# A change to a kernel

A Trainium2 kernel in raw Bass. Each change is traced through the code before it is run; then its result is given, and at the end why.

## The inputs

From the reference program:

~~~python
kernel_name = 'mk_dlrm_tower_d1_rec_r8_18cb6b'
~~~

The reference program's inputs, by name, type and shape:

~~~text
dense_ctx: float32 [2048, 16]
ids: int32 [2048, 32]
tbl_0: float32 [125000, 16]
tbl_1: float32 [12500, 16]
tbl_2: float32 [1000, 16]
tbl_3: float32 [1000, 16]
tbl_4: float32 [12500, 16]
tbl_5: float32 [1250, 16]
tbl_6: float32 [125000, 16]
tbl_7: float32 [12500, 16]
tbl_8: float32 [1000, 16]
tbl_9: float32 [1250, 16]
tbl_10: float32 [1250, 16]
tbl_11: float32 [1000, 16]
tbl_12: float32 [1250, 16]
tbl_13: float32 [1250, 16]
tbl_14: float32 [1250, 16]
tbl_15: float32 [125000, 16]
tbl_16: float32 [1000, 16]
tbl_17: float32 [125000, 16]
tbl_18: float32 [1250, 16]
tbl_19: float32 [12500, 16]
tbl_20: float32 [12500, 16]
tbl_21: float32 [1000, 16]
tbl_22: float32 [1000, 16]
tbl_23: float32 [12500, 16]
tbl_24: float32 [125000, 16]
tbl_25: float32 [12500, 16]
tbl_26: float32 [1250, 16]
tbl_27: float32 [1250, 16]
tbl_28: float32 [1000, 16]
tbl_29: float32 [125000, 16]
tbl_30: float32 [1000, 16]
tbl_31: float32 [12500, 16]
W_top1: float32 [208, 512]
b_top1: float32 [512]
W_top2: float32 [512, 256]
b_top2: float32 [256]
W_top3: float32 [256, 1]
L0_rec_W0: float32 [32, 32, 64]
L0_rec_W1: float32 [32, 64, 64]
L0_rec_W2: float32 [32, 64, 64]
~~~

## The kernel

This version passes the check below.

~~~python
from contextlib import ExitStack
import concourse.bass as bass
import numpy as np
from concourse import mybir
FP32 = mybir.dt.float32
F32R = mybir.dt.float32r
I32 = mybir.dt.int32
U32 = mybir.dt.uint32
ACT = mybir.ActivationFunctionType
ALU = mybir.AluOpType
B, M, D, K = 2048, 32, 16, 64
NB = 128
BT = B // NB
BLK = 512
BLOCKS = B * D // BLK
PAIRS = BLOCKS // 2
H1, H2, ND = 512, 256, 16
ST = 5
FOLD = 128 * ST
GT = 4
UNITS = BLOCKS * GT
OFF = 6
LAST = UNITS + OFF
KEPT = 10
PARTS = [(1, 32, 96), (0, 0, 32), (0, 96, 128)]
BUFS = 2
TURN_AT = (0, 1)
SUMS_AT = {(1, 0): 0, (2, 0): 1, (3, 2): 2, (4, 0): 3, (4, 3): 4}
L0_AT = {(3, 1): 0, (3, 3): 1, (4, 2): 2, (5, 0): 3, (5, 2): 4}
PIECES = 9
GROUPS = [(0, 4), (4, 4), (8, 4), (12, 2), (14, 1), (15, 1)]
def pieces_at():
    at = {}
    for g, (first, tiles) in enumerate(GROUPS[:-1]):
        start = 16 * (first + tiles - 1) + 31
        for q in range(PIECES):
            if g < 3:
                at[start + 8 * (q // 2) + 2 * (q % 2), 2] = (g, q)
            elif g == 3:
                at[start + 2 + 2 * q, 2] = (g, q)
            else:
                at[start + 3 + q // 3, 1 + q % 3] = (g, q)
    return at
PIECES_AT = pieces_at()
def next_pair(n):
    return (n // 8 + 1, n % 8) if n // 8 + 1 < PAIRS else (None, None)
def tower(nc, dense, ids, tables, w_top1, b_top1, w_top2, b_top2, w_top3, w0, w1, w2,
          sel_sums, sel_fold, identity, x0_rows, out):
    with ExitStack() as ctx:
        def sb(name, shape, dt=FP32):
            return ctx.enter_context(nc.sbuf_tensor(name, shape, dt))
        def pb(name, shape):
            return ctx.enter_context(nc.psum_tensor(name, shape, FP32))
        def sem(name):
            return ctx.enter_context(nc.semaphore(name))
        ident = sb("ident", [128, 128])
        ident_r = sb("ident_r", [128, 128], F32R)
        sums = sb("sums", [128, ST, 128], F32R)
        u = sb("u", [128, ST, K])
        wk = {1: sb("w1s", [128, 16, K]), 2: sb("w2s", [128, 16, K])}
        wt_a = sb("wt_a", [128, H1])
        wt_b = sb("wt_b", [K + ND + 1, H1])
        wt2 = sb("wt2", [128, H1 // 128, H2])
        wt3 = sb("wt3", [128, H2 // 128])
        bt2 = sb("bt2", [128, H2 // 128])
        idx = sb("idx", [128, BT, M], I32)
        emb = [sb(f"emb{i}", [128, M, D]) for i in range(2)]
        parts = sb("parts", [128, D, 2, M], F32R)
        x0 = [sb(f"x0_{i}", [128, BLK], F32R) for i in range(2)]
        sq = [sb(f"sq{i}", [128, 2, BLK]) for i in range(2)]
        fields = sb("fields", [M, 2, BLK])
        prod = sb("prod", [128, 2 * BUFS, GT, BLK])
        kept = sb("kept", [128, KEPT, GT, BLK])
        zin = sb("zin", [128, 6, BLK])
        x3y = sb("x3y", [128, 4, BLK])
        x3 = x3y[0:K, :, :]
        y = x3y[96:97, :, :].rearrange("p a b -> p (a b)")
        z12 = sb("z12", [128, 2, 4 * NB])
        z3d = sb("z3d", [K + ND + 1, B])
        h1 = sb("h1", [128, H1 // 128, 4 * NB])
        h2 = sb("h2", [128, H2 // 128, 4 * NB])
        flat = prod[:, :, :, :].rearrange("p a b n -> p (a b n)")
        fold = flat[:, 0:8 * FOLD].rearrange("p (a c) -> p a c", c=FOLD)
        at = 8 * FOLD
        w0_in = flat[:, at:at + 8 * K].rearrange("p (a c) -> p a c", c=K)
        at += 8 * K
        sums_raw = flat[:, at:at + ST * 128].rearrange("p (a c) -> p a c", c=128)
        at += ST * 128
        dense_in = flat[:, at:at + BT * (ND + 1)].rearrange("p (a c) -> p a c", c=ND + 1)
        xp = {1: pb("xp1", [128, BLK]), 2: pb("xp2", [128, BLK])}
        accs = pb("accs", [128, 2, BLK])
        acc0 = pb("acc0", [128, BLK])
        wide = pb("wide", [128, 2, BLK])
        exch = pb("exch", [128, BLK])
        s_ids0 = sem("ids_first_loaded")
        s_ids = sem("ids_loaded")
        s_const = sem("consts_loaded")
        s_w0 = sem("w0_loaded")
        s_w12 = sem("w12_loaded")
        s_wtop = sem("wtop_loaded")
        s_gather = [sem(f"gathered{i}") for i in range(2)]
        s_sel = sem("selectors_ready")
        s_ones = sem("ones_ready")
        s_dtr = sem("dense_transposed")
        s_dt = sem("dense_t_ready")
        s_fold = sem("fold_done")
        s_u = sem("u_ready")
        s_high = sem("high_ready")
        s_low = sem("low_ready")
        s_wide = sem("wide_ready")
        s_took = sem("wide_taken")
        s_l0 = sem("l0_tile_done")
        s_stored = sem("fields_stored")
        s_kept = [sem(f"rows_kept{i}") for i in range(KEPT)]
        s_prod = {1: sem("prod1_ready"), 2: sem("prod2_ready")}
        s_unit = sem("unit_done")
        s_x = {1: sem("x1_ready"), 2: sem("x2_ready")}
        s_xz = {1: sem("x1_taken"), 2: sem("x2_taken"), 3: sem("x3_taken")}
        s_zp = sem("z12_pair_added")
        s_zt = sem("z12_folding")
        s_z12 = sem("z12_ready")
        s_z3p = sem("z3_pair_added")
        s_z3t = sem("z3_folding")
        s_z3 = sem("z3_ready")
        s_ev = sem("event_ready")
        s_taken = sem("event_taken")
        s_out = sem("out_stored")
        block = ctx.enter_context(nc.Block())
        @block.sync
        def _(sp):
            sp.dma_start(idx[:, 0, :], ids[0:NB, :]).then_inc(s_ids0, 16)
            sp.dma_start(ident[:, :], identity).then_inc(s_const, 16)
            sp.dma_start(dense_in[:, :, 0:ND], dense.rearrange("(t p) f -> p t f", p=NB)).then_inc(s_const, 16)
            sp.dma_start(sums_raw[:, :, :], sel_sums).then_inc(s_const, 16)
            sp.dma_start(idx[:, 1:BT, :], ids[NB:B, :].rearrange("(t p) f -> p t f", p=NB)).then_inc(s_ids, 16)
            for l, w in ((1, w1), (2, w2)):
                for lo, r in ((0, 0), (32, 1), (64, 1), (96, 0)):
                    sp.dma_start(wk[l][lo:lo + 32, :, :],
                                 w.rearrange("(r t) h k -> r h t k", r=2)[r, lo % 64:lo % 64 + 32])\
                        .then_inc(s_w12, 16)
            sp.dma_start(wt_a[:, :], w_top1[0:2 * K, :]).then_inc(s_wtop, 16)
            sp.dma_start(wt_b[0:K + ND, :], w_top1[2 * K:3 * K + ND, :]).then_inc(s_wtop, 16)
            sp.dma_start(wt_b[K + ND:K + ND + 1, :], b_top1.rearrange("(a n) -> a n", a=1)).then_inc(s_wtop, 16)
            sp.dma_start(wt2[:, :, :], w_top2.rearrange("(k p) n -> p k n", p=128)).then_inc(s_wtop, 16)
            sp.dma_start(wt3[:, :], w_top3.rearrange("(k p) n -> p (k n)", p=128),
                         allow_slow_non_contiguous=True).then_inc(s_wtop, 16)
            sp.dma_start(bt2[:, :], b_top2.rearrange("(k p) -> p k", p=128),
                         allow_slow_non_contiguous=True).then_inc(s_wtop, 16)
            def store_fields(p):
                sp.wait_ge(s_took, 6 * p + 2)
                sp.dma_start(x0_rows[p].rearrange("j m n -> m j n"), fields[:, :, :]).then_inc(s_stored, 16)
            def keep_rows(n):
                s, g = n // 4, n % 4
                if n >= KEPT:
                    sp.wait_ge(s_prod[2], n - KEPT + 1)
                for r, lo, hi in PARTS:
                    row = 16 * r + GT * g
                    sp.dma_start(
                        kept[lo:hi, n % KEPT, :, :].rearrange("p a n -> p (a n)"),
                        x0_rows[s // 2, s % 2:s % 2 + 1, row:row + GT, :].rearrange("j m n -> j (m n)")
                        .to_broadcast([hi - lo, GT * BLK])).then_inc(s_kept[n % KEPT], 16)
            store_fields(0)
            for n in range(UNITS):
                if n % 8 == 6 and n // 8 + 1 < PAIRS:
                    store_fields(n // 8 + 1)
                if n % 8 == 0:
                    sp.wait_ge(s_stored, 16 * (n // 8 + 1))
                keep_rows(n)
            for g, (first, tiles) in enumerate(GROUPS):
                sp.wait_ge(s_taken, 7 * (g + 1))
                c = slice(first * NB, (first + tiles) * NB)
                sp.dma_start(out.rearrange("b one -> one b")[:, c], y[:, c]).then_inc(s_out, 16)
            sp.wait_ge(s_out, 16 * len(GROUPS))
        @block.gpsimd
        def _(pool):
            def gather(t, lo, hi):
                if lo == 0 and t >= 2:
                    pool.wait_ge(s_high, t - 1)
                    pool.wait_ge(s_low, t - 1)
                for m in range(lo, hi):
                    pool.indirect_dma_start(
                        emb[t % 2][:, m, :], None, tables[m],
                        bass.IndirectOffsetOnAxis(ap=idx[:, t, m:m + 1].bitcast(U32), axis=0)
                    ).then_inc(s_gather[t % 2], 16)
            def z12_pair(pair):
                a = 2 * (pair % 3)
                pool.wait_ge(s_xz[1], 2 * pair + 2)
                pool.wait_ge(s_xz[2], 2 * pair + 2)
                pool.tensor_tensor(zin[:, a, :], zin[:, a, :], zin[:, a + 1, :], ALU.add).then_inc(s_zp, 1)
            def z12_fold(t):
                a, b = 2 * (2 * t % 3), 2 * ((2 * t + 1) % 3)
                pool.wait_ge(s_zp, 2 * t + 2)
                pool.tensor_tensor(zin[:, a, :], zin[:, a, :], zin[:, b, :], ALU.add).then_inc(s_zt, 1)
                pool.wait_ge(s_zt, 2 * t + 1)
                pool.tensor_tensor(zin[:, a, 0:2 * NB], zin[:, a, 0:2 * NB], zin[:, a, 2 * NB:4 * NB],
                                   ALU.add).then_inc(s_zt, 1)
                pool.wait_ge(s_zt, 2 * t + 2)
                g = [i for i, (first, tiles) in enumerate(GROUPS) if first <= t < first + tiles][0]
                c = (t - GROUPS[g][0]) * NB
                if g >= 2:
                    pool.wait_ge(s_ev, 7 * (g - 2) + 4)
                pool.tensor_tensor(z12[:, g % 2, c:c + NB], zin[:, a, 0:NB], zin[:, a, NB:2 * NB],
                                   ALU.add).then_inc(s_z12, 1)
            def z3_pair(pair):
                a = 2 * (pair % 2)
                pool.wait_ge(s_xz[3], 2 * pair + 2)
                pool.tensor_tensor(x3[:, a, :], x3[:, a, :], x3[:, a + 1, :], ALU.add).then_inc(s_z3p, 1)
            def z3_fold(t):
                pool.wait_ge(s_z3p, 2 * t + 2)
                pool.tensor_tensor(x3[:, 0, :], x3[:, 0, :], x3[:, 2, :], ALU.add).then_inc(s_z3t, 1)
                pool.wait_ge(s_z3t, 2 * t + 1)
                pool.tensor_tensor(x3[:, 0, 0:2 * NB], x3[:, 0, 0:2 * NB], x3[:, 0, 2 * NB:4 * NB],
                                   ALU.add).then_inc(s_z3t, 1)
                pool.wait_ge(s_z3t, 2 * t + 2)
                pool.tensor_tensor(z3d[0:K, t * NB:(t + 1) * NB], x3[:, 0, 0:NB], x3[:, 0, NB:2 * NB],
                                   ALU.add).then_inc(s_z3, 1)
            pool.memset(dense_in[:, :, ND:ND + 1], 1.0).then_inc(s_ones, 1)
            pool.wait_ge(s_ids0, 16)
            gather(0, 0, M)
            pool.wait_ge(s_ids, 16)
            gather(1, 0, M)
            for s in range(BLOCKS + 1):
                t, quarter = (s + 2) // 4, (s + 2) % 4
                if t + 2 < BT:
                    if s == 0:
                        gather(2, 0, M // 2)
                    gather(t + 2, quarter * M // 4, (quarter + 1) * M // 4)
                if s < BLOCKS and s % 2:
                    z12_pair(s // 2)
                if s < BLOCKS and s % 4 == 3:
                    z12_fold(s // 4)
                if s > 0 and (s - 1) % 2:
                    z3_pair((s - 1) // 2)
                if s > 0 and (s - 1) % 4 == 3:
                    z3_fold((s - 1) // 4)
        @block.scalar
        def _(act):
            act.dma_start(w0_in[:, :, :], w0.rearrange("m h k -> (m h) k").rearrange("(a p) k -> p a k", p=128))\
                .then_inc(s_w0, 16)
            act.dma_start(fold[:, :, :], sel_fold).then_inc(s_w0, 16)
            def split_high(t):
                act.wait_ge(s_gather[t % 2], 16 * M * (t // 2 + 1))
                nc.scalar.copy(parts[:, :, 0, :], emb[t % 2][:, :, :].rearrange("p m d -> p d m"))\
                    .then_inc(s_high, 1)
            def take_x0(p):
                act.wait_ge(s_wide, 6 * p + 1)
                nc.scalar.copy(x0[p % 2][:, :], wide[:, 0, :]).then_inc(s_took, 1)
            def square(p, t):
                k = ST * p + t
                if k >= 2:
                    act.wait_ge(s_l0, k - 1)
                act.wait_ge(s_wide, 6 * p + 2 + t)
                if t == 0:
                    if p:
                        act.wait_ge(s_stored, 16 * p)
                    nc.scalar.copy(fields[:, :, :], wide[0:M, :, :])
                nc.scalar.activation(sq[k % 2][:, :, :], wide[:, :, :], ACT.Square).then_inc(s_took, 1)
            def take_x1(s):
                j = s % 2
                act.wait_ge(s_l0, ST * (s // 2 + 1))
                if s:
                    act.wait_ge(s_prod[1], 4 * s)
                src = acc0[64 * j:64 * j + 64, :]
                nc.scalar.activation(xp[1][0:64, :], src, ACT.Relu)
                nc.scalar.activation(xp[1][64:128, :], src, ACT.Relu).then_inc(s_x[1], 1)
                if s >= 6:
                    act.wait_ge(s_z12, (s - 6) // 4 + 1)
                nc.scalar.activation(zin[0:64, s % 6, :], src, ACT.Relu).then_inc(s_xz[1], 1)
            def take_x2(s):
                act.wait_ge(s_unit, 4 * s + 4)
                if s:
                    act.wait_ge(s_prod[2], 4 * s)
                src = accs[0:64, s % 2, :]
                nc.scalar.activation(xp[2][0:64, :], src, ACT.Relu)
                nc.scalar.activation(xp[2][64:128, :], src, ACT.Relu).then_inc(s_x[2], 1)
                if s >= 6:
                    act.wait_ge(s_z12, (s - 6) // 4 + 1)
                nc.scalar.activation(zin[64:128, s % 6, :], src, ACT.Relu).then_inc(s_xz[2], 1)
            def take_x3(s):
                act.wait_ge(s_unit, 4 * s + 4 + OFF)
                if s >= 4:
                    act.wait_ge(s_z3, s // 4)
                nc.scalar.activation(x3[:, s % 4, :], accs[64:128, s % 2, :], ACT.Relu).then_inc(s_xz[3], 1)
            def take_event(g, e):
                first, tiles = GROUPS[g]
                n = tiles * NB
                act.wait_ge(s_ev, 7 * g + e + 1)
                if e < 4:
                    nc.scalar.activation(h1[:, e, 0:n], exch[:, 0:n], ACT.Relu).then_inc(s_taken, 1)
                elif e < 6:
                    nc.scalar.activation(h2[:, e - 4, 0:n], exch[:, 0:n], ACT.Relu,
                                         bias=bt2[:, e - 4:e - 3]).then_inc(s_taken, 1)
                else:
                    nc.scalar.copy(y[:, first * NB:first * NB + n], exch[0:1, 0:n]).then_inc(s_taken, 1)
            act.wait_ge(s_fold, 1)
            nc.scalar.copy(u[:, :, :], exch[:, 0:ST * K].rearrange("p (t k) -> p t k", k=K)).then_inc(s_u, 1)
            split_high(0)
            take_x0(0)
            for t in range(ST):
                square(0, t)
            take_x1(0)
            act.wait_ge(s_wtop, 16 * 6)
            for n in range(LAST):
                p, o = next_pair(n)
                for i in range(GT):
                    if n % 16 == 4 and i == 1 and n // 16 + 1 < BT:
                        split_high(n // 16 + 1)
                    if n % 4 == (OFF - 1) % 4 and i == 0 and 0 <= n - OFF + 1 < UNITS:
                        take_x2((n - OFF + 1) // 4)
                    if n % 4 == (OFF + 4) % 4 and i == 0 and n >= OFF + 4:
                        take_x3((n - OFF - 4) // 4)
                    if p and (o, i) == TURN_AT:
                        take_x0(p)
                    if p and (o, i) in SUMS_AT:
                        square(p, SUMS_AT[o, i])
                    if n % 4 == 2 and i == 2 and n + 2 < UNITS:
                        take_x1((n + 2) // 4)
                    if (n, i) in PIECES_AT:
                        g, q = PIECES_AT[n, i]
                        if q < 4 or q == 8:
                            take_event(g, min(q, 6))
                        elif q % 2:
                            take_event(g, 4 + (q - 4) // 2)
            take_x3(BLOCKS - 1)
            for e in range(7):
                take_event(len(GROUPS) - 1, e)
        @block.vector
        def _(dve):
            dve.wait_ge(s_const, 16 * 3)
            nc.vector.tensor_copy(sums[:, :, :], sums_raw[:, :, :]).then_inc(s_sel, 1)
            nc.vector.tensor_copy(ident_r[:, :], ident[:, :]).then_inc(s_sel, 1)
            dve.wait_ge(s_dtr, 1)
            for c, bank in enumerate((wide[:, 0, :], wide[:, 1, :], xp[1][:, :], xp[2][:, :])):
                nc.vector.tensor_copy(z3d[K:K + ND + 1, c * BLK:(c + 1) * BLK], bank[0:ND + 1, :])\
                    .then_inc(s_dt, 1)
            def split_low(t):
                dve.wait_ge(s_high, t + 1)
                nc.vector.tensor_tensor(parts[:, :, 1, :], emb[t % 2][:, :, :].rearrange("p m d -> p d m"),
                                        parts[:, :, 0, :].bitcast(FP32), ALU.subtract).then_inc(s_low, 1)
            def products(layer, n, q):
                if q % 4 == 0:
                    dve.wait_ge(s_x[layer], q // 4 + 1)
                if layer == 1:
                    dve.wait_ge(s_kept[q % KEPT], 48 * (q // KEPT + 1))
                if n >= BUFS:
                    dve.wait_ge(s_unit, n - BUFS + 1)
                nc.vector.tensor_tensor(prod[:, BUFS * (layer - 1) + n % BUFS, :, :], kept[:, q % KEPT, :, :],
                                        xp[layer][:, :].unsqueeze(1).to_broadcast([128, GT, BLK]),
                                        ALU.mult).then_inc(s_prod[layer], 1)
            split_low(0)
            for n in range(LAST):
                if n < UNITS:
                    products(1, n, n)
                if n >= OFF:
                    products(2, n, n - OFF)
                if n % 16 == 6 and n // 16 + 1 < BT:
                    split_low(n // 16 + 1)
        @block.tensor
        def _(pe):
            mm = nc.tensor.matmul
            def turn(p):
                if p % 2 == 0:
                    pe.wait_ge(s_low, p // 2 + 1)
                if p:
                    pe.wait_ge(s_took, 6 * p)
                for i in range(4):
                    d = 8 * (p % 2) + 2 * i
                    last = mm(wide[:, 0, i * NB:(i + 1) * NB],
                              parts[:, d:d + 2, :, :].rearrange("p j a m -> p (j a m)"), ident_r[:, :],
                              start=True, stop=True)
                last.then_inc(s_wide, 1)
            def sum_fields(p, t):
                pe.wait_ge(s_took, 6 * p + 1 + t)
                for j in range(2):
                    last = mm(wide[:, j, :], sums[64 * j:64 * j + 64, t, :], x0[p % 2][64 * j:64 * j + 64, :],
                              start=True, stop=True)
                last.then_inc(s_wide, 1)
            def l0_tile(p, t):
                k = ST * p + t
                pe.wait_ge(s_took, 6 * p + 2 + t)
                if t == 0 and p:
                    pe.wait_ge(s_xz[1], 2 * p)
                for j in range(2):
                    last = mm(acc0[64 * j:64 * j + 64, :], u[:, t, :], sq[k % 2][:, j, :],
                              start=t == 0, stop=t == ST - 1)
                last.then_inc(s_l0, 1)
            def contract(layer, n, q, i):
                t = GT * (q % 4) + i
                s = q // 4
                if i == 0:
                    pe.wait_ge(s_prod[layer], q + 1)
                if t == 0 and s >= 2:
                    pe.wait_ge(s_xz[layer + 1], s - 1)
                return mm(accs[64 * (layer - 1):64 * layer, s % 2, :], wk[layer][:, t, :],
                          prod[:, BUFS * (layer - 1) + n % BUFS, i, :], start=t == 0, stop=t == 15)
            def piece(g, q):
                first, tiles = GROUPS[g]
                n = tiles * NB
                if q < 4 or q % 2 == 0:
                    e = 7 * g + (q if q < 4 else q // 2 + 2)
                    if e:
                        pe.wait_ge(s_taken, e)
                if q < 4:
                    if q == 0:
                        pe.wait_ge(s_z12, first + tiles)
                        pe.wait_ge(s_z3, first + tiles)
                    c = slice(q * 128, (q + 1) * 128)
                    mm(exch[:, 0:n], wt_a[:, c], z12[:, g % 2, 0:n], start=True, stop=False)
                    mm(exch[:, 0:n], wt_b[:, c], z3d[:, first * NB:first * NB + n],
                       start=False, stop=True).then_inc(s_ev, 1)
                elif q < 8:
                    j = (q - 4) // 2
                    for k in (0, 1) if q % 2 == 0 else (2, 3):
                        last = mm(exch[:, 0:n], wt2[:, k, j * 128:(j + 1) * 128], h1[:, k, 0:n],
                                  start=k == 0, stop=k == 3)
                    if q % 2:
                        last.then_inc(s_ev, 1)
                else:
                    for k in range(2):
                        last = mm(exch[0:1, 0:n], wt3[:, k:k + 1], h2[:, k, 0:n], start=k == 0, stop=k == 1)
                    last.then_inc(s_ev, 1)
            pe.wait_ge(s_const, 16 * 3)
            pe.wait_ge(s_ones, 1)
            banks = (wide[:, 0, :], wide[:, 1, :], xp[1][:, :], xp[2][:, :])
            for b in range(BT):
                last = nc.tensor.transpose(banks[b // 4][0:ND + 1, b % 4 * NB:(b % 4 + 1) * NB],
                                           dense_in[:, b, :], ident[:, :])
            last.then_inc(s_dtr, 1)
            pe.wait_ge(s_w0, 16 * 2)
            for t in range(ST):
                for a in range(8):
                    last = mm(exch[:, t * K:(t + 1) * K], fold[:, a, t * 128:(t + 1) * 128], w0_in[:, a, :],
                              start=a == 0, stop=a == 7)
            last.then_inc(s_fold, 1)
            pe.wait_ge(s_sel, 2)
            pe.wait_ge(s_dt, 4)
            turn(0)
            pe.wait_ge(s_u, 1)
            for t in range(ST):
                sum_fields(0, t)
                if t:
                    l0_tile(0, t - 1)
            l0_tile(0, ST - 1)
            pe.wait_ge(s_w12, 16 * 8)
            pe.wait_ge(s_wtop, 16 * 6)
            for n in range(LAST):
                p, o = next_pair(n)
                for i in range(GT):
                    if n < UNITS:
                        last = contract(1, n, n, i)
                    if n >= OFF:
                        last = contract(2, n, n - OFF, i)
                    if i == GT - 1:
                        last.then_inc(s_unit, 1)
                    if p and (o, i) == TURN_AT:
                        turn(p)
                    if p and (o, i) in SUMS_AT:
                        sum_fields(p, SUMS_AT[o, i])
                    if p and (o, i) in L0_AT:
                        l0_tile(p, L0_AT[o, i])
                    if (n, i) in PIECES_AT:
                        piece(*PIECES_AT[n, i])
            for q in range(PIECES):
                piece(len(GROUPS) - 1, q)
def kernel(**inputs):
    import numpy as _np
    import concourse.bacc as _bacc
    from concourse import mybir as _mybir
    from concourse.bass_utils import run_bass_kernel_spmd as _run
    nc = _bacc.Bacc("TRN2", target_bir_lowering=False, num_devices=1)
    arrays = {}
    def dram(name, a):
        a = _np.ascontiguousarray(a)
        arrays[f"in_{name}"] = a
        return nc.dram_tensor(f"in_{name}", a.shape, _mybir.dt.from_np(a.dtype), kind="ExternalInput").ap()
    args = {n: dram(n, inputs[n]) for n in inputs}
    p = _np.arange(128)[:, None, None]
    t = _np.arange(ST)[None, :, None]
    q = _np.arange(128)[None, None, :]
    shift = 4 * t + q // M
    sel_sums = (((p % M == q % M) | (p % M == (q % M + shift) % M)) & (shift <= M // 2)).astype(_np.float32)
    m, h = _np.arange(M)[:, None, None], _np.arange(M)[None, :, None]
    col = _np.arange(FOLD)[None, None, :]
    shift, a = col // M, col % M
    z = (a + shift) % M
    pair = ((m == a) & (h == z)) | ((m == z) & (h == a) & (shift < M // 2))
    own = 1.0 * ((m == a) & (h == a)) - 0.5 * ((m == a) ^ (h == a))
    sel_fold = _np.where(shift == 0, own, _np.where(shift <= M // 2, 0.5 * pair, 0.0)).astype(_np.float32)
    sel_fold = sel_fold.reshape(M * M // 128, 128, FOLD).transpose(1, 0, 2)
    x0_rows = nc.dram_tensor("x0_rows", (PAIRS, 2, M, BLK), FP32, kind="Internal").ap()
    out = nc.dram_tensor("out_0", (B, 1), FP32, kind="ExternalOutput").ap()
    tower(nc, args["dense_ctx"], args["ids"], [args[f"tbl_{f}"] for f in range(M)],
          args["W_top1"], args["b_top1"], args["W_top2"], args["b_top2"], args["W_top3"],
          args["L0_rec_W0"], args["L0_rec_W1"], args["L0_rec_W2"],
          dram("sel_sums", sel_sums), dram("sel_fold", sel_fold),
          dram("identity", _np.eye(128, dtype=_np.float32)), x0_rows, out)
    r = _run(nc, [arrays], core_ids=[0])
    return r.results[0]["out_0"]
~~~

## The check

Each version is built for the chip and then run in the instruction-level simulator with its race detector on. The run must end, and the outputs must be finite and agree with the reference within bounds. A version can fail by a data race, a semaphore race, a deadlock, NaN or inf, wrong values, a read of memory that it has not written, or a refusal by the build. The simulator fills memory that was never written with NaN and refuses most reads of bytes that still belong to an earlier tile.

## Change 1, to the kernel above

~~~diff
--- before.py
+++ after.py
@@ -8,6 +8,7 @@
 U32 = mybir.dt.uint32
 ACT = mybir.ActivationFunctionType
 ALU = mybir.AluOpType
+AXIS = mybir.AxisListType
 B, M, D, K = 2048, 32, 16, 64
 NB = 128
 BT = B // NB
@@ -16,19 +17,19 @@
 PAIRS = BLOCKS // 2
 H1, H2, ND = 512, 256, 16
 ST = 5
-FOLD = 128 * ST
 GT = 4
 UNITS = BLOCKS * GT
 OFF = 6
 LAST = UNITS + OFF
 KEPT = 10
 PARTS = [(1, 32, 96), (0, 0, 32), (0, 96, 128)]
-BUFS = 2
-TURN_AT = (0, 1)
-SUMS_AT = {(1, 0): 0, (2, 0): 1, (3, 2): 2, (4, 0): 3, (4, 3): 4}
-L0_AT = {(3, 1): 0, (3, 3): 1, (4, 2): 2, (5, 0): 3, (5, 2): 4}
+BUFS = {1: 3, 2: 2}
+TURN_AT = (0, 0)
+SUMS_AT = {(1, 0): 0, (1, 3): 1, (2, 2): 2, (3, 1): 3, (4, 0): 4}
+L0_AT = {(3, 0): 0, (3, 2): 1, (4, 1): 2, (4, 3): 3, (5, 1): 4}
 PIECES = 9
 GROUPS = [(0, 4), (4, 4), (8, 4), (12, 2), (14, 1), (15, 1)]
+LAST_GROUP = len(GROUPS) - 1
 def pieces_at():
     at = {}
     for g, (first, tiles) in enumerate(GROUPS[:-1]):
@@ -44,8 +45,8 @@
 PIECES_AT = pieces_at()
 def next_pair(n):
     return (n // 8 + 1, n % 8) if n // 8 + 1 < PAIRS else (None, None)
-def tower(nc, dense, ids, tables, w_top1, b_top1, w_top2, b_top2, w_top3, w0, w1, w2,
-          sel_sums, sel_fold, identity, x0_rows, out):
+def tower(nc, dense_t, ids, tables, w_top1, b_top1, w_top2, b_top2, w_top3, w0_pairs, w0_all, w1, w2,
+          sel_sums, identity, x0_rows, out):
     with ExitStack() as ctx:
         def sb(name, shape, dt=FP32):
             return ctx.enter_context(nc.sbuf_tensor(name, shape, dt))
@@ -53,7 +54,6 @@
             return ctx.enter_context(nc.psum_tensor(name, shape, FP32))
         def sem(name):
             return ctx.enter_context(nc.semaphore(name))
-        ident = sb("ident", [128, 128])
         ident_r = sb("ident_r", [128, 128], F32R)
         sums = sb("sums", [128, ST, 128], F32R)
         u = sb("u", [128, ST, K])
@@ -68,25 +68,28 @@
         parts = sb("parts", [128, D, 2, M], F32R)
         x0 = [sb(f"x0_{i}", [128, BLK], F32R) for i in range(2)]
         sq = [sb(f"sq{i}", [128, 2, BLK]) for i in range(2)]
-        fields = sb("fields", [M, 2, BLK])
-        prod = sb("prod", [128, 2 * BUFS, GT, BLK])
+        prod = {l: sb(f"prod{l}", [128, BUFS[l], GT, BLK]) for l in (1, 2)}
         kept = sb("kept", [128, KEPT, GT, BLK])
         zin = sb("zin", [128, 6, BLK])
-        x3y = sb("x3y", [128, 4, BLK])
-        x3 = x3y[0:K, :, :]
-        y = x3y[96:97, :, :].rearrange("p a b -> p (a b)")
+        x3f = sb("x3f", [128, 4, BLK])
+        x3 = x3f[0:K, :, :]
+        fields = x3f[96:128, 0:2, :]
         z12 = sb("z12", [128, 2, 4 * NB])
-        z3d = sb("z3d", [K + ND + 1, B])
+        z3d = sb("z3d", [K + ND + 1, 2, 4 * NB])
         h1 = sb("h1", [128, H1 // 128, 4 * NB])
         h2 = sb("h2", [128, H2 // 128, 4 * NB])
-        flat = prod[:, :, :, :].rearrange("p a b n -> p (a b n)")
-        fold = flat[:, 0:8 * FOLD].rearrange("p (a c) -> p a c", c=FOLD)
-        at = 8 * FOLD
-        w0_in = flat[:, at:at + 8 * K].rearrange("p (a c) -> p a c", c=K)
-        at += 8 * K
-        sums_raw = flat[:, at:at + ST * 128].rearrange("p (a c) -> p a c", c=128)
-        at += ST * 128
-        dense_in = flat[:, at:at + BT * (ND + 1)].rearrange("p (a c) -> p a c", c=ND + 1)
+        y = sb("y", [128, BT])
+        flat = prod[1][:, :, :, :].rearrange("p a b n -> p (a b n)")
+        pairs_in = flat[:, 0:2 * ST * K].rearrange("p (a t k) -> p a t k", a=2, t=ST)
+        at = 2 * ST * K
+        all_in = flat[0:M, at:at + 2 * M * K].rearrange("p (m k) -> p m k", k=K)
+        at += 2 * M * K
+        wsum = flat[0:M, at:at + K]
+        at += K
+        ident = flat[:, at:at + 128]
+        flat = prod[2][:, :, :, :].rearrange("p a b n -> p (a b n)")
+        sums_raw = flat[:, 0:ST * 128].rearrange("p (t c) -> p t c", c=128)
+        twice = flat[:, ST * 128:ST * 128 + ST * K].rearrange("p (t k) -> p t k", k=K)
         xp = {1: pb("xp1", [128, BLK]), 2: pb("xp2", [128, BLK])}
         accs = pb("accs", [128, 2, BLK])
         acc0 = pb("acc0", [128, BLK])
@@ -100,10 +103,8 @@
         s_wtop = sem("wtop_loaded")
         s_gather = [sem(f"gathered{i}") for i in range(2)]
         s_sel = sem("selectors_ready")
-        s_ones = sem("ones_ready")
-        s_dtr = sem("dense_transposed")
-        s_dt = sem("dense_t_ready")
-        s_fold = sem("fold_done")
+        s_dense = sem("dense_loaded")
+        s_wadd = sem("w0_added")
         s_u = sem("u_ready")
         s_high = sem("high_ready")
         s_low = sem("low_ready")
@@ -113,7 +114,7 @@
         s_stored = sem("fields_stored")
         s_kept = [sem(f"rows_kept{i}") for i in range(KEPT)]
         s_prod = {1: sem("prod1_ready"), 2: sem("prod2_ready")}
-        s_unit = sem("unit_done")
+        s_done = {1: sem("unit1_done"), 2: sem("unit2_done")}
         s_x = {1: sem("x1_ready"), 2: sem("x2_ready")}
         s_xz = {1: sem("x1_taken"), 2: sem("x2_taken"), 3: sem("x3_taken")}
         s_zp = sem("z12_pair_added")
@@ -129,9 +130,8 @@
         @block.sync
         def _(sp):
             sp.dma_start(idx[:, 0, :], ids[0:NB, :]).then_inc(s_ids0, 16)
-            sp.dma_start(ident[:, :], identity).then_inc(s_const, 16)
-            sp.dma_start(dense_in[:, :, 0:ND], dense.rearrange("(t p) f -> p t f", p=NB)).then_inc(s_const, 16)
-            sp.dma_start(sums_raw[:, :, :], sel_sums).then_inc(s_const, 16)
+            sp.dma_start(ident, identity).then_inc(s_const, 16)
+            sp.dma_start(sums_raw, sel_sums).then_inc(s_const, 16)
             sp.dma_start(idx[:, 1:BT, :], ids[NB:B, :].rearrange("(t p) f -> p t f", p=NB)).then_inc(s_ids, 16)
             for l, w in ((1, w1), (2, w2)):
                 for lo, r in ((0, 0), (32, 1), (64, 1), (96, 0)):
@@ -148,7 +148,7 @@
                          allow_slow_non_contiguous=True).then_inc(s_wtop, 16)
             def store_fields(p):
                 sp.wait_ge(s_took, 6 * p + 2)
-                sp.dma_start(x0_rows[p].rearrange("j m n -> m j n"), fields[:, :, :]).then_inc(s_stored, 16)
+                sp.dma_start(x0_rows[p].rearrange("j m n -> m j n"), fields).then_inc(s_stored, 16)
             def keep_rows(n):
                 s, g = n // 4, n % 4
                 if n >= KEPT:
@@ -159,17 +159,20 @@
                         kept[lo:hi, n % KEPT, :, :].rearrange("p a n -> p (a n)"),
                         x0_rows[s // 2, s % 2:s % 2 + 1, row:row + GT, :].rearrange("j m n -> j (m n)")
                         .to_broadcast([hi - lo, GT * BLK])).then_inc(s_kept[n % KEPT], 16)
+            def store_y(g):
+                first, tiles = GROUPS[g]
+                sp.wait_ge(s_taken, 7 * g + (7 if g < LAST_GROUP else 4))
+                sp.dma_start(out.rearrange("(t p) one -> p (t one)", p=NB)[:, first:first + tiles],
+                             y[:, first:first + tiles], allow_slow_non_contiguous=True).then_inc(s_out, 16)
             store_fields(0)
             for n in range(UNITS):
-                if n % 8 == 6 and n // 8 + 1 < PAIRS:
-                    store_fields(n // 8 + 1)
+                if n == 8 or (n % 8 == 6 and 6 < n and n // 8 + 1 < PAIRS):
+                    store_fields((n + 2) // 8)
                 if n % 8 == 0:
                     sp.wait_ge(s_stored, 16 * (n // 8 + 1))
                 keep_rows(n)
-            for g, (first, tiles) in enumerate(GROUPS):
-                sp.wait_ge(s_taken, 7 * (g + 1))
-                c = slice(first * NB, (first + tiles) * NB)
-                sp.dma_start(out.rearrange("b one -> one b")[:, c], y[:, c]).then_inc(s_out, 16)
+            for g in range(len(GROUPS)):
+                store_y(g)
             sp.wait_ge(s_out, 16 * len(GROUPS))
         @block.gpsimd
         def _(pool):
@@ -212,9 +215,12 @@
                 pool.tensor_tensor(x3[:, 0, 0:2 * NB], x3[:, 0, 0:2 * NB], x3[:, 0, 2 * NB:4 * NB],
                                    ALU.add).then_inc(s_z3t, 1)
                 pool.wait_ge(s_z3t, 2 * t + 2)
-                pool.tensor_tensor(z3d[0:K, t * NB:(t + 1) * NB], x3[:, 0, 0:NB], x3[:, 0, NB:2 * NB],
+                g = [i for i, (first, tiles) in enumerate(GROUPS) if first <= t < first + tiles][0]
+                c = (t - GROUPS[g][0]) * NB
+                if g >= 2:
+                    pool.wait_ge(s_ev, 7 * (g - 2) + 4)
+                pool.tensor_tensor(z3d[0:K, g % 2, c:c + NB], x3[:, 0, 0:NB], x3[:, 0, NB:2 * NB],
                                    ALU.add).then_inc(s_z3, 1)
-            pool.memset(dense_in[:, :, ND:ND + 1], 1.0).then_inc(s_ones, 1)
             pool.wait_ge(s_ids0, 16)
             gather(0, 0, M)
             pool.wait_ge(s_ids, 16)
@@ -235,9 +241,14 @@
                     z3_fold((s - 1) // 4)
         @block.scalar
         def _(act):
-            act.dma_start(w0_in[:, :, :], w0.rearrange("m h k -> (m h) k").rearrange("(a p) k -> p a k", p=128))\
-                .then_inc(s_w0, 16)
-            act.dma_start(fold[:, :, :], sel_fold).then_inc(s_w0, 16)
+            act.dma_start(pairs_in, w0_pairs).then_inc(s_w0, 16)
+            act.dma_start(all_in, w0_all).then_inc(s_w0, 16)
+            def load_dense(g):
+                first, tiles = GROUPS[g]
+                if g >= 2:
+                    act.wait_ge(s_ev, 7 * (g - 2) + 4)
+                act.dma_start(z3d[K:K + ND + 1, g % 2, 0:tiles * NB],
+                              dense_t[:, first * NB:(first + tiles) * NB]).then_inc(s_dense, 16)
             def split_high(t):
                 act.wait_ge(s_gather[t % 2], 16 * M * (t // 2 + 1))
                 nc.scalar.copy(parts[:, :, 0, :], emb[t % 2][:, :, :].rearrange("p m d -> p d m"))\
@@ -253,7 +264,7 @@
                 if t == 0:
                     if p:
                         act.wait_ge(s_stored, 16 * p)
-                    nc.scalar.copy(fields[:, :, :], wide[0:M, :, :])
+                    nc.scalar.copy(fields, wide[0:M, :, :])
                 nc.scalar.activation(sq[k % 2][:, :, :], wide[:, :, :], ACT.Square).then_inc(s_took, 1)
             def take_x1(s):
                 j = s % 2
@@ -267,7 +278,7 @@
                     act.wait_ge(s_z12, (s - 6) // 4 + 1)
                 nc.scalar.activation(zin[0:64, s % 6, :], src, ACT.Relu).then_inc(s_xz[1], 1)
             def take_x2(s):
-                act.wait_ge(s_unit, 4 * s + 4)
+                act.wait_ge(s_done[1], 4 * s + 4)
                 if s:
                     act.wait_ge(s_prod[2], 4 * s)
                 src = accs[0:64, s % 2, :]
@@ -277,7 +288,7 @@
                     act.wait_ge(s_z12, (s - 6) // 4 + 1)
                 nc.scalar.activation(zin[64:128, s % 6, :], src, ACT.Relu).then_inc(s_xz[2], 1)
             def take_x3(s):
-                act.wait_ge(s_unit, 4 * s + 4 + OFF)
+                act.wait_ge(s_done[2], 4 * s + 4)
                 if s >= 4:
                     act.wait_ge(s_z3, s // 4)
                 nc.scalar.activation(x3[:, s % 4, :], accs[64:128, s % 2, :], ACT.Relu).then_inc(s_xz[3], 1)
@@ -291,9 +302,21 @@
                     nc.scalar.activation(h2[:, e - 4, 0:n], exch[:, 0:n], ACT.Relu,
                                          bias=bt2[:, e - 4:e - 3]).then_inc(s_taken, 1)
                 else:
-                    nc.scalar.copy(y[:, first * NB:first * NB + n], exch[0:1, 0:n]).then_inc(s_taken, 1)
-            act.wait_ge(s_fold, 1)
-            nc.scalar.copy(u[:, :, :], exch[:, 0:ST * K].rearrange("p (t k) -> p t k", k=K)).then_inc(s_u, 1)
+                    nc.scalar.copy(y[:, first:first + tiles], exch[:, 0:tiles]).then_inc(s_taken, 1)
+                if e == 3 and g + 2 < len(GROUPS):
+                    load_dense(g + 2)
+            def take_last(e):
+                act.wait_ge(s_ev, 7 * LAST_GROUP + e + 1)
+                if e == 0:
+                    nc.scalar.activation(h1[:, :, 0:NB], exch[:, :].rearrange("p (c n) -> p c n", n=NB),
+                                         ACT.Relu).then_inc(s_taken, 1)
+                elif e < 3:
+                    nc.scalar.activation(h2[:, e - 1, 0:NB], exch[:, (e - 1) * NB:e * NB], ACT.Relu,
+                                         bias=bt2[:, e - 1:e]).then_inc(s_taken, 1)
+                else:
+                    nc.scalar.copy(y[:, BT - 1:BT], exch[:, 2 * NB:2 * NB + 1]).then_inc(s_taken, 1)
+            load_dense(0)
+            load_dense(1)
             split_high(0)
             take_x0(0)
             for t in range(ST):
@@ -313,7 +336,7 @@
                         take_x0(p)
                     if p and (o, i) in SUMS_AT:
                         square(p, SUMS_AT[o, i])
-                    if n % 4 == 2 and i == 2 and n + 2 < UNITS:
+                    if n % 4 == 2 and i == 0 and n + 2 < UNITS:
                         take_x1((n + 2) // 4)
                     if (n, i) in PIECES_AT:
                         g, q = PIECES_AT[n, i]
@@ -322,37 +345,42 @@
                         elif q % 2:
                             take_event(g, 4 + (q - 4) // 2)
             take_x3(BLOCKS - 1)
-            for e in range(7):
-                take_event(len(GROUPS) - 1, e)
+            for e in range(4):
+                take_last(e)
         @block.vector
         def _(dve):
-            dve.wait_ge(s_const, 16 * 3)
-            nc.vector.tensor_copy(sums[:, :, :], sums_raw[:, :, :]).then_inc(s_sel, 1)
-            nc.vector.tensor_copy(ident_r[:, :], ident[:, :]).then_inc(s_sel, 1)
-            dve.wait_ge(s_dtr, 1)
-            for c, bank in enumerate((wide[:, 0, :], wide[:, 1, :], xp[1][:, :], xp[2][:, :])):
-                nc.vector.tensor_copy(z3d[K:K + ND + 1, c * BLK:(c + 1) * BLK], bank[0:ND + 1, :])\
-                    .then_inc(s_dt, 1)
+            dve.wait_ge(s_const, 16 * 2)
+            nc.vector.tensor_copy(sums[:, :, :], sums_raw).then_inc(s_sel, 1)
+            nc.vector.tensor_copy(ident_r[:, :], ident).then_inc(s_sel, 1)
+            dve.wait_ge(s_w0, 16 * 2)
+            nc.vector.tensor_tensor(twice, pairs_in[:, 0, :, :], pairs_in[:, 1, :, :], ALU.add)\
+                .then_inc(s_wadd, 1)
+            nc.vector.tensor_reduce(wsum, all_in.rearrange("p m k -> p k m"), AXIS.X, ALU.add).then_inc(s_wadd, 1)
+            dve.wait_ge(s_wadd, 2)
+            nc.vector.tensor_scalar(u[:, :, :], twice, 0.5, None, ALU.mult).then_inc(s_wadd, 1)
+            dve.wait_ge(s_wadd, 3)
+            nc.vector.scalar_tensor_tensor(u[0:M, 0, :], wsum, -0.5, twice[0:M, 0, :], ALU.mult, ALU.add)\
+                .then_inc(s_u, 1)
             def split_low(t):
                 dve.wait_ge(s_high, t + 1)
                 nc.vector.tensor_tensor(parts[:, :, 1, :], emb[t % 2][:, :, :].rearrange("p m d -> p d m"),
                                         parts[:, :, 0, :].bitcast(FP32), ALU.subtract).then_inc(s_low, 1)
-            def products(layer, n, q):
+            def products(layer, q):
                 if q % 4 == 0:
                     dve.wait_ge(s_x[layer], q // 4 + 1)
                 if layer == 1:
                     dve.wait_ge(s_kept[q % KEPT], 48 * (q // KEPT + 1))
-                if n >= BUFS:
-                    dve.wait_ge(s_unit, n - BUFS + 1)
-                nc.vector.tensor_tensor(prod[:, BUFS * (layer - 1) + n % BUFS, :, :], kept[:, q % KEPT, :, :],
+                if q >= BUFS[layer]:
+                    dve.wait_ge(s_done[layer], q - BUFS[layer] + 1)
+                nc.vector.tensor_tensor(prod[layer][:, q % BUFS[layer], :, :], kept[:, q % KEPT, :, :],
                                         xp[layer][:, :].unsqueeze(1).to_broadcast([128, GT, BLK]),
                                         ALU.mult).then_inc(s_prod[layer], 1)
             split_low(0)
             for n in range(LAST):
                 if n < UNITS:
-                    products(1, n, n)
+                    products(1, n)
                 if n >= OFF:
-                    products(2, n, n - OFF)
+                    products(2, n - OFF)
                 if n % 16 == 6 and n // 16 + 1 < BT:
                     split_low(n // 16 + 1)
         @block.tensor
@@ -384,56 +412,62 @@
                     last = mm(acc0[64 * j:64 * j + 64, :], u[:, t, :], sq[k % 2][:, j, :],
                               start=t == 0, stop=t == ST - 1)
                 last.then_inc(s_l0, 1)
-            def contract(layer, n, q, i):
+            def contract(layer, q, i):
                 t = GT * (q % 4) + i
                 s = q // 4
                 if i == 0:
                     pe.wait_ge(s_prod[layer], q + 1)
                 if t == 0 and s >= 2:
                     pe.wait_ge(s_xz[layer + 1], s - 1)
-                return mm(accs[64 * (layer - 1):64 * layer, s % 2, :], wk[layer][:, t, :],
-                          prod[:, BUFS * (layer - 1) + n % BUFS, i, :], start=t == 0, stop=t == 15)
+                last = mm(accs[64 * (layer - 1):64 * layer, s % 2, :], wk[layer][:, t, :],
+                          prod[layer][:, q % BUFS[layer], i, :], start=t == 0, stop=t == 15)
+                if i == GT - 1:
+                    last.then_inc(s_done[layer], 1)
+            def h1_rows(g, q, at):
+                n = GROUPS[g][1] * NB
+                for src, w in ((z12[:, g % 2, 0:n], wt_a), (z3d[:, g % 2, 0:n], wt_b)):
+                    for c in range(2):
+                        col = 128 * q + 64 * c
+                        last = mm(exch[64 * c:64 * c + 64, at:at + n], w[:, col:col + 64], src,
+                                  start=w is wt_a, stop=w is wt_b)
+                return last
+            def h2_rows(g, j, at, steps):
+                n = GROUPS[g][1] * NB
+                for k in steps:
+                    for c in range(2):
+                        col = 128 * j + 64 * c
+                        last = mm(exch[64 * c:64 * c + 64, at:at + n], wt2[:, k, col:col + 64], h1[:, k, 0:n],
+                                  start=k == 0, stop=k == 3)
+                return last
+            def y_rows(g, at):
+                for t in range(GROUPS[g][1]):
+                    for k in range(2):
+                        for c in range(2):
+                            b = t * NB + 64 * c
+                            last = mm(exch[64 * c:64 * c + 64, at + t:at + t + 1], h2[:, k, b:b + 64],
+                                      wt3[:, k:k + 1], start=k == 0, stop=k == 1)
+                return last
+            def sums_ready(g):
+                first, tiles = GROUPS[g]
+                pe.wait_ge(s_dense, 16 * (g + 1))
+                pe.wait_ge(s_z12, first + tiles)
+                pe.wait_ge(s_z3, first + tiles)
             def piece(g, q):
-                first, tiles = GROUPS[g]
-                n = tiles * NB
                 if q < 4 or q % 2 == 0:
                     e = 7 * g + (q if q < 4 else q // 2 + 2)
                     if e:
                         pe.wait_ge(s_taken, e)
+                if q == 0:
+                    sums_ready(g)
                 if q < 4:
-                    if q == 0:
-                        pe.wait_ge(s_z12, first + tiles)
-                        pe.wait_ge(s_z3, first + tiles)
-                    c = slice(q * 128, (q + 1) * 128)
-                    mm(exch[:, 0:n], wt_a[:, c], z12[:, g % 2, 0:n], start=True, stop=False)
-                    mm(exch[:, 0:n], wt_b[:, c], z3d[:, first * NB:first * NB + n],
-                       start=False, stop=True).then_inc(s_ev, 1)
+                    h1_rows(g, q, 0).then_inc(s_ev, 1)
                 elif q < 8:
-                    j = (q - 4) // 2
-                    for k in (0, 1) if q % 2 == 0 else (2, 3):
-                        last = mm(exch[:, 0:n], wt2[:, k, j * 128:(j + 1) * 128], h1[:, k, 0:n],
-                                  start=k == 0, stop=k == 3)
+                    last = h2_rows(g, (q - 4) // 2, 0, (0, 1) if q % 2 == 0 else (2, 3))
                     if q % 2:
                         last.then_inc(s_ev, 1)
                 else:
-                    for k in range(2):
-                        last = mm(exch[0:1, 0:n], wt3[:, k:k + 1], h2[:, k, 0:n], start=k == 0, stop=k == 1)
-                    last.then_inc(s_ev, 1)
-            pe.wait_ge(s_const, 16 * 3)
-            pe.wait_ge(s_ones, 1)
-            banks = (wide[:, 0, :], wide[:, 1, :], xp[1][:, :], xp[2][:, :])
-            for b in range(BT):
-                last = nc.tensor.transpose(banks[b // 4][0:ND + 1, b % 4 * NB:(b % 4 + 1) * NB],
-                                           dense_in[:, b, :], ident[:, :])
-            last.then_inc(s_dtr, 1)
-            pe.wait_ge(s_w0, 16 * 2)
-            for t in range(ST):
-                for a in range(8):
-                    last = mm(exch[:, t * K:(t + 1) * K], fold[:, a, t * 128:(t + 1) * 128], w0_in[:, a, :],
-                              start=a == 0, stop=a == 7)
-            last.then_inc(s_fold, 1)
+                    y_rows(g, 0).then_inc(s_ev, 1)
             pe.wait_ge(s_sel, 2)
-            pe.wait_ge(s_dt, 4)
             turn(0)
             pe.wait_ge(s_u, 1)
             for t in range(ST):
@@ -447,11 +481,9 @@
                 p, o = next_pair(n)
                 for i in range(GT):
                     if n < UNITS:
-                        last = contract(1, n, n, i)
+                        contract(1, n, i)
                     if n >= OFF:
-                        last = contract(2, n, n - OFF, i)
-                    if i == GT - 1:
-                        last.then_inc(s_unit, 1)
+                        contract(2, n - OFF, i)
                     if p and (o, i) == TURN_AT:
                         turn(p)
                     if p and (o, i) in SUMS_AT:
@@ -460,8 +492,17 @@
                         l0_tile(p, L0_AT[o, i])
                     if (n, i) in PIECES_AT:
                         piece(*PIECES_AT[n, i])
-            for q in range(PIECES):
-                piece(len(GROUPS) - 1, q)
+            g = LAST_GROUP
+            pe.wait_ge(s_taken, 7 * g)
+            sums_ready(g)
+            for q in range(4):
+                last = h1_rows(g, q, q * NB)
+            last.then_inc(s_ev, 1)
+            pe.wait_ge(s_taken, 7 * g + 1)
+            for j in range(2):
+                h2_rows(g, j, j * NB, range(4)).then_inc(s_ev, 1)
+            pe.wait_ge(s_taken, 7 * g + 3)
+            y_rows(g, 2 * NB).then_inc(s_ev, 1)
 def kernel(**inputs):
     import numpy as _np
     import concourse.bacc as _bacc
@@ -473,26 +514,28 @@
         a = _np.ascontiguousarray(a)
         arrays[f"in_{name}"] = a
         return nc.dram_tensor(f"in_{name}", a.shape, _mybir.dt.from_np(a.dtype), kind="ExternalInput").ap()
-    args = {n: dram(n, inputs[n]) for n in inputs}
+    args = {n: dram(n, inputs[n]) for n in inputs if n not in ("dense_ctx", "L0_rec_W0")}
     p = _np.arange(128)[:, None, None]
     t = _np.arange(ST)[None, :, None]
     q = _np.arange(128)[None, None, :]
     shift = 4 * t + q // M
     sel_sums = (((p % M == q % M) | (p % M == (q % M + shift) % M)) & (shift <= M // 2)).astype(_np.float32)
-    m, h = _np.arange(M)[:, None, None], _np.arange(M)[None, :, None]
-    col = _np.arange(FOLD)[None, None, :]
-    shift, a = col // M, col % M
-    z = (a + shift) % M
-    pair = ((m == a) & (h == z)) | ((m == z) & (h == a) & (shift < M // 2))
-    own = 1.0 * ((m == a) & (h == a)) - 0.5 * ((m == a) ^ (h == a))
-    sel_fold = _np.where(shift == 0, own, _np.where(shift <= M // 2, 0.5 * pair, 0.0)).astype(_np.float32)
-    sel_fold = sel_fold.reshape(M * M // 128, 128, FOLD).transpose(1, 0, 2)
+    w0 = _np.asarray(inputs["L0_rec_W0"])
+    w0_pairs = _np.zeros((128, 2, ST, K), _np.float32)
+    for s in range(M // 2 + 1):
+        for a in range(M):
+            row, tile = s % 4 * M + a, s // 4
+            w0_pairs[row, 0, tile] = w0[a, (a + s) % M]
+            if s < M // 2:
+                w0_pairs[row, 1, tile] = w0[(a + s) % M, a]
+    w0_all = _np.concatenate([w0, w0.transpose(1, 0, 2)], axis=1)
+    dense_t = _np.concatenate([_np.asarray(inputs["dense_ctx"]).T, _np.ones((1, B), _np.float32)])
     x0_rows = nc.dram_tensor("x0_rows", (PAIRS, 2, M, BLK), FP32, kind="Internal").ap()
     out = nc.dram_tensor("out_0", (B, 1), FP32, kind="ExternalOutput").ap()
-    tower(nc, args["dense_ctx"], args["ids"], [args[f"tbl_{f}"] for f in range(M)],
+    tower(nc, dram("dense_t", dense_t), args["ids"], [args[f"tbl_{f}"] for f in range(M)],
           args["W_top1"], args["b_top1"], args["W_top2"], args["b_top2"], args["W_top3"],
-          args["L0_rec_W0"], args["L0_rec_W1"], args["L0_rec_W2"],
-          dram("sel_sums", sel_sums), dram("sel_fold", sel_fold),
+          dram("w0_pairs", w0_pairs), dram("w0_all", w0_all), args["L0_rec_W1"], args["L0_rec_W2"],
+          dram("sel_sums", sel_sums),
           dram("identity", _np.eye(128, dtype=_np.float32)), x0_rows, out)
     r = _run(nc, [arrays], core_ids=[0])
     return r.results[0]["out_0"]
~~~

### Trace

1. Hunks in order.
 - Constants: `BUFS` becomes 3 and 2 per layer, and `TURN_AT`, `SUMS_AT`, `L0_AT` move.
 - Buffers: `ident` becomes a view. `prod` splits in two, `fields` moves to `x3f[96:128, 0:2]`, `z3d` becomes two slots, `y` becomes [128, 16]. Startup views lie in `prod[1]` and `prod[2]`.
 - Semaphores: `s_ones`, `s_dtr`, `s_dt`, `s_fold` go; `s_dense`, `s_wadd`, `s_done` come.
 - Sync queue: two constant loads, `store_fields(1)` at n = 8, `store_y`.
 - Pool: `z3d` is written by slot, with a wait on `s_ev`.
 - Scalar: `load_dense`, `take_last`, and an earlier `take_x1`.
 - Vector: `u` is built by four operations, and products wait on `s_done`.
 - Tensor: 64-column matmuls, a new tail, startup transposes and fold removed.
 - Host: `w0_pairs`, `w0_all`, `dense_t`.

2. Space, in fp32 words per partition.
 - `ident_r` 128, `sums` 640, `u` 320, `wk` 2048, `wt_a` and `wt_b` 1024, `wt2` 1024, `wt3` and `bt2` 4, `idx` 512.
 - `emb` 1024, `parts` 1024, `x0` 1024, `sq` 2048, `prod` 10240, `kept` 20480, `zin` 3072, `x3f` 2048.
 - `z12` 1024, `z3d` 1024, `h1` 2048, `h2` 1024, `y` 16.
 - The total is 51796 words, or 207184 bytes, under about 208 KiB. The old total was 51908 words, so it shrinks.

3. Startup views. `prod[1]` has 6144 words; 640 + 4096 + 64 + 128 = 4928. `prod[2]` has 4096 words; 640 + 320 = 960. Can a product overwrite a view still in use? `products(1, 0)` waits for `s_x[1]`, which needs `s_l0`, which needs `pe.wait_ge(s_u, 1)`. The last vector operation on the views raises `s_u`, and PE also takes `s_sel` 2 before `turn(0)`. That chain closes it.

4. Values of `u`.
 - At shift 0 `twice` = 2w[a,a] and `wsum` = 2w[a,a] + rest. The final operation gives 2w − w − rest/2 = w − rest/2, the old `own` term.
 - Shifts 1 to 15 give half of both orders. Shift 16 gives half of one order, and row a+16 supplies the other.
 - The same-engine reads are held by `s_wadd` 2, and the overwrite of `u[0:M, 0, :]` by `s_wadd` 3. The values agree with the old fold.

5. Moved schedule, pair p, positions as (o, i).
 - ACT's `square(p, 2)` at (2,2) needs L0 tile 0, which PE issues at (3,0). That tile needs `s_xz[1] >= 2p`, raised by `take_x1(2p-1)` at ACT (2,0), earlier in ACT order.
 - `take_x1` there waits for products through o = 3. DVE needs `s_x[2]` for its layer-2 product at o = 2, and `take_x2` at ACT (1,0) gives it.
 - `square(p, 3)` at (3,1) waits for the tile at (3,2), and `square(p, 4)` at (4,0) for the tile at (4,1). Both tiles read earlier squares only.
 - `store_fields(1)` at SP n = 8 needs `square(1, 0)` at ACT n = 1, fed by rows 0 and 1. At SP n = 14, store 2 needs ACT n = 9. No cycle appears.

6. `s_done`. Layer 1 at q = 3 waits for 1 and reuses slot 0, read by q = 0. Layer 2 at q = 2 waits for 1. At the last trip, q = 255 of layer 1 waits for 253, covering q = 252, and 255 − 252 = 3 is the same slot. `take_x2(s)` wants 4s+4 of layer 1. Counts match.

7. `fields` on partitions 96–127 and `x3` on 0–63 share no byte. PSUM partitions 0–31 go to SBUF start 96, a 32-aligned start with 32 rows.

8. Who fills `z3d[64:81]` before PE reads it? `load_dense(0)` and `load_dense(1)` are issued back to back on the ACT queue. For g < 2 there is no wait, and both carry `.then_inc(s_dense, 16)`. PE for group 0 runs `pe.wait_ge(s_dense, 16 * (g + 1))`, which is 16.
 - Up to 32 can arrive from two transfers in flight. Does queue order make the first 16 belong to load 0? The Trainium skill's DMA page says completion is not FIFO per issuing engine. It also says that with two DMAs in flight on one semaphore an intermediate count can be met by the later one's increments.
 - Does another wait order load 0 before load 1? ACT next takes `s_gather`, and nothing before `piece(0, 0)` at n = 79 waits on `s_dense`. So the wait at 16 can be met by load 1, or by a mix, while slot 0 rows 64–80 are unproven.

9. The same at later groups. `load_dense(2)` is issued once `s_ev` reaches 4. Group 1 waits for 32 with load 2 possibly in flight, and the count can reach 48. The wait can be met without load 1 or load 0 being complete. Elsewhere partial waits are kept apart: `s_ids0` against `s_ids` on one queue, ten `s_kept`, and gathers gated by `s_high`. `s_dense` alone lacks this.

10. Reuse of `z3d` slots. Load 2 and the pool's write for g = 2 wait for `s_ev` 4, after all four h1 pieces of group 0. For g = 5 both want 7·3+4 = 25. The reuse holds.

11. Accumulation flags. `h1_rows` starts c = 0 in quadrants 0–1 and c = 1 in 2–3, so neither start clears the other's bits. Tail groups finish before the next start in their quadrants of that bank. `y_rows` gives samples on partitions, matching `out` viewed as "p (t one)".

12. Tail overlap. `h2_rows(g, j, j * NB, range(4)).then_inc(s_ev, 1)` raises `7g+2` after j = 0, and PE goes straight on to j = 1, writing `exch` columns 128–255. `take_last(1)` waits for exactly `7g+2` and reads columns 0–127 of all partitions. The bytes differ, but bank and quadrants are equal, and no wait separates them. The PSUM page says such a pair collides at different columns too. This is a second fault, met after n = 261.

13. Weighing. The build, space, values and waits without `s_dense` stand. The ambiguous `s_dense` wait comes first, at group 0 around n = 79, and exists in the wait structure on every schedule. The `exch` bank conflict comes only in the tail. The forecast is a semaphore race on `s_dense`, with the bank conflict the next most likely report.

Verdict before the run: it fails with a semaphore race (chance of passing: 12 in 100).

### Result

The version failed with a semaphore race.

~~~text
SemaphoreRace: PE (I-7459) waits for semaphore $109 dense_loaded >= 16, which can be met by Activation (I-3133) (incremented it to 16) and also by Activation (I-3134) (incremented it to 32): on hardware the wait may pass after either.
~~~

## Trying a fix

Steps 8 and 9 found it: the PE wait (I-7459) on `dense_loaded` >= 16 can be met by either ACT load, I-3133 or I-3134. Each `z3d` slot needs its own count. Step 12's shared `exch` bank is mended too: the second `h2_rows` has to wait for the first evacuation.

~~~diff
--- before.py
+++ after.py
@@ -104,5 +104,5 @@
         s_gather = [sem(f"gathered{i}") for i in range(2)]
         s_sel = sem("selectors_ready")
-        s_dense = sem("dense_loaded")
+        s_dense = [sem(f"dense_loaded{i}") for i in range(2)]
         s_wadd = sem("w0_added")
         s_u = sem("u_ready")
@@ -249,5 +249,5 @@
                     act.wait_ge(s_ev, 7 * (g - 2) + 4)
                 act.dma_start(z3d[K:K + ND + 1, g % 2, 0:tiles * NB],
-                              dense_t[:, first * NB:(first + tiles) * NB]).then_inc(s_dense, 16)
+                              dense_t[:, first * NB:(first + tiles) * NB]).then_inc(s_dense[g % 2], 16)
             def split_high(t):
                 act.wait_ge(s_gather[t % 2], 16 * M * (t // 2 + 1))
@@ -450,5 +450,5 @@
             def sums_ready(g):
                 first, tiles = GROUPS[g]
-                pe.wait_ge(s_dense, 16 * (g + 1))
+                pe.wait_ge(s_dense[g % 2], 16 * (g // 2 + 1))
                 pe.wait_ge(s_z12, first + tiles)
                 pe.wait_ge(s_z3, first + tiles)
@@ -499,6 +499,6 @@
                 last = h1_rows(g, q, q * NB)
             last.then_inc(s_ev, 1)
-            pe.wait_ge(s_taken, 7 * g + 1)
             for j in range(2):
+                pe.wait_ge(s_taken, 7 * g + 1 + j)
                 h2_rows(g, j, j * NB, range(4)).then_inc(s_ev, 1)
             pe.wait_ge(s_taken, 7 * g + 3)
~~~

Groups 0, 2, 4 and 1, 3, 5 each count 16, 32, 48. Load g + 2 follows `s_ev` at 7g + 4, hence PE's wait for load g, so no later load can meet an earlier wait. One semaphore is added and no space. In the tail, `take_last(1)` needs only the first `h2_rows`, so the new wait at 7g + 2 closes no cycle. A fault hidden behind the first report remains the main risk. Chance of passing: 85 in 100.

The patched version passed the check.

The pass confirms that the wait that was reported is now unambiguous, and that the added tail wait neither deadlocks nor changes the values beyond the bounds. The patched version was not run on a chip. Two semaphores, one per slot, cure the fault. The tail wait gives up the overlap of the second `h2_rows` with the first evacuation. No run tested that hunk alone, so its need rests on the PSUM page.

## Why change 1 failed

The message names the case: two DMAs can each meet the wait. An increment that a wait does not count is safe when it is ordered after that wait, or after the increments that the wait counts. Load 1 was ordered neither after PE's wait for 16 nor after load 0. The Trainium skill's DMA page gives the hardware ground: completion is not FIFO per issuing engine.

Before the change, the dense rows came in one DMA on `s_const`, and PE and DVE waited for the full `16 * 3` of its three loads, so no partial count was read.

By that page a chip is exposed too: PE could read dense rows that have not landed. At n = 79 load 0 has probably long landed; no chip run shows a wrong result.

The trace in hindsight. The forecast was right. Step 8 decided it, with the two ungated loads and the wait for 16, and step 9 extended it to group 1, where load 2 can bring the count to 48. Recounted: 51796 words make 207184 bytes, `PIECES_AT` puts group 0 at n = 79, and q = 255 waits for 253.

The runs settle only the `s_dense` doubt. Step 12 was not reported, and no run had the tail unpatched with `s_dense` mended. By the PSUM page its conflict stands in the failing version: PE writes `exch` columns 128 to 255 while ACT may read columns 0 to 127 of that bank. The patched version does not have it, because PE waits for `s_taken` at 7g + 2 before the second `h2_rows`.

To carry over. When a change puts several DMAs on one semaphore and waits for a partial count, check that each DMA the wait does not count is ordered after that wait or after the counted DMAs have landed; if one is ordered after neither, the count does not name which transfer has landed.
